# A change to a kernel

A Trainium2 kernel in raw Bass. Each change is traced through the code before it is run; then its result is given, and at the end why.

## The inputs

From the reference program:

~~~python
kernel_name = 'mk_metaformer_d2_conv_nchw256_r4_e4d76e'
~~~

The reference program's inputs, by name, type and shape:

~~~text
x: float32 [8, 64, 24, 24]
L0_conv_w11: float32 [32, 64]
L0_conv_g1: float32 [32]
L0_conv_b1: float32 [32]
L0_conv_m1: float32 [32]
L0_conv_v1: float32 [32]
L0_conv_w12: float32 [64, 496]
L0_conv_g2: float32 [64]
L0_conv_b2: float32 [64]
L0_conv_m2: float32 [64]
L0_conv_v2: float32 [64]
L0_conv_wfc: float32 [64, 128]
L0_conv_bfc: float32 [64]
L0_ffn_Wr: float32 [64, 8]
L0_ffn_br: float32 [8]
L0_ffn_W1: float32 [8, 64, 128]
L0_ffn_b1: float32 [8, 128]
L0_ffn_W2: float32 [8, 128, 64]
L0_ffn_b2: float32 [8, 64]
L0_ffn_gamma: float32 [64]
L0_ffn_beta: float32 [64]
L1_conv_w: float32 [64, 64, 3, 3]
L1_ffn_Wg: float32 [64, 8]
L1_ffn_bg: float32 [8]
L1_ffn_W1: float32 [8, 64, 256]
L1_ffn_b1: float32 [8, 256]
L1_ffn_W2: float32 [8, 256, 64]
L1_ffn_b2: float32 [8, 64]
~~~

## The kernel

This version passes the check below. Parts that the changes do not touch are left out, as marked.

~~~python
from contextlib import ExitStack
import numpy as np
import concourse.bass as bass
from concourse import mybir
BATCH, CH, HT, WD = 8, 64, 24, 24
PIX = HT * WD
MID = 32
EXP = 8
F0 = 128
F1 = 256
HID = F1 // 128
PAIRS = BATCH // 2
COLS = PAIRS * PIX
BANK = 384
TILE = 128
NT = COLS // TILE
NCH = COLS // BANK
CT = BANK // TILE
GROUPS = 2
GCH = NCH // GROUPS
GCOLS = COLS // GROUPS
GTILES = NT // GROUPS
GN = 2 * GTILES
PIECES = 4
PIECE = BANK // PIECES
HALFPIX = PIX // 2
ROWS = HT // 2
GT = 4
TAPS = 9
PADW = WD + 2
PADN = (HT + 2) * PADW
CAPACITY = -(-BATCH * PIX * 5 // (4 * EXP))
UNITS = EXP * HID
TEAM = 2
TEAMS = EXP // TEAM
BLOCKS = F1 // 64
F32 = mybir.dt.float32
F32R = mybir.dt.float32r
I32 = mybir.dt.int32
ALU = mybir.AluOpType
ACT = mybir.ActivationFunctionType
AX = mybir.AxisListType.X
EARLY = {
    "center": 128, "piece_mean": 4 * 32, "bn1": 4, "bn2": 4, "bfc": 1, "piece_rows": 4 * 128, "w11": 128,
    "l1_sum": 4 * 32, "w12": GT * CH, "half_rows": 4 * 128, "wfcy": 128, "wfcx": 128, "ident": 128,
    "turned": GT * 128,
}
MIX0 = {
    "wr": EXP, "br": EXP, "iota": EXP, "eye8": 8, "diag": 16, "half": BATCH,
    "ones8": 128, "b2": CH, "gamma": 1, "beta": 1, "w1": EXP * F0, "w2b1": EXP * (CH + 1),
}
LATE = {
# ... lines 53 to 55 left out
def places(table):
    out, at = {}, 0
    for name, n in table.items():
        out[name] = (at, at + n)
        at += n
    return out, at
def chunk(c):
    return slice(c * BANK, (c + 1) * BANK)
def tiles(c):
    return range(CT * c, CT * (c + 1))
def chunks_for(p):
    return -(-(p + 1) * PIX // BANK)
def chunks_under(q):
    return -(-(SPANS[q][0] + SPANS[q][1]) // BANK)
def images_for(c):
    return -(-(c + 1) * BANK // PIX)
def images_in(c):
    return c * BANK // PIX
def pieces(c):
    out, a = [], c * BANK
    while a < (c + 1) * BANK:
        p, y0 = a // PIX, a % PIX // WD
        ny = min(HT - y0, ((c + 1) * BANK - a) // WD)
        out.append((p, y0, ny))
        a += ny * WD
    return out
RT_SUM, RT_L1, RT_SOFT1, RT_PICKED, RT_L2, RT_IDX, RT_DIFF, RT_WD, RT_WB, RT_WDT, RT_B2 = 1, 3, 5, 11, 12, 13, 15, 21, 22, 23, 24
GT_LOGITS, GT_APART, GT_ALL = 1, 9, 18
GATE_PIECES = 4
FAR = 3e38
SPANS = [(0, 512), (512, 512), (1024, 512), (1536, 512), (2048, 256)]
STEPS = len(SPANS) * TEAMS * BLOCKS
RING = 2
HELD = 4
BOTH_FROM = 7
GATE_LOADS = [[(0, 2), (2, 4), (4, 8)]] + [[(0, 8)]] * (len(SPANS) - 1)
LN_BANK = [[6, 7, 5, 0, 1, 6], [7, 6, 7, 6, 7, 5]]
BATCHES = [[[0], [1, 2], [3, 4, 5]], [[0, 1, 2], [3, 4], [5]]] + [[[0, 1, 2], [3, 4, 5]]] * 3
ROWS_AT = [0, 3, 6, 6, 6]
SUMS_BANK = [[6, 7, 0], [7, 7, 5]]
AMP_BANK = [2, 3]
Y_BANK = [4, 0]
FC_BANK = [5, 1]
SLOTS = 8
TURNED_BANK = [5, 7]
GROUP_BANK = [0, 6]
CONV_PAIR = [1, 2, 1, 2, 3, 3, 3, 3]
LOGIT_BANK = [3, 6]
TURN_BANK = [[4, 5, 4], [7, 6, 7]]
def batch_of(i, c):
    return next(b for b, cs in enumerate(BATCHES[i]) if c in cs)
def sums_bank(i, b):
    return SUMS_BANK[i][b] if i < 2 else ln_bank(i, BATCHES[i][b][1])
def same_bank(i, c):
    return max([k for k in range(c) if ln_bank(i, k) == ln_bank(i, c)], default=None)
def ln_bank(i, c):
    return LN_BANK[i][c] if i < 2 else GROUP_BANK[c // GCH] + (c % GCH + i) % 2
# ... lines 113 to 121 left out
RAMP = [("center", 0, 0), ("center", 0, 1), ("moments", 0, 0), ("root", 0, 0), ("center", 0, 2), ("moments", 0, 1), ("moments", 0, 2),
# ... lines 123 to 125 left out
SHIFTED_AT = -2
SHIFTED_STEP = 0.5
# ... lines 128 to 162 left out
NORM_AT = {
# ... lines 164 to 168 left out
PARTS = {2: False, 3: True, 4: False}
GATE_AT = {
# ... lines 171 to 174 left out
def norm(i, g):
    at = NORM_AT
    out = [(at["root"][0], ("root", i, g))]
    for k in range(GCH):
        for name in ("center", "moments", "spread", "parts")[:4 if PARTS[i] else 3]:
            first, apart = at["center" if name == "moments" else name]
            out.append((first + k * apart, (name, i, GCH * g + k)))
    return out
def gate_steps(g):
    at = GATE_AT
    return ([(at["logits"][0], ("logits", g))] + [(at["gate"][0] + k * at["gate"][1], ("gate", g, k)) for k in range(GATE_PIECES)]
            + [(at["turn"][0] + k * at["turn"][1], ("turn", g, k)) for k in range(3)])
def stages(g):
    return {"norm2": norm(2, g), "norm3": norm(3, g), "conv": [(k, ("conv", 4 * g + k)) for k in range(4)],
            "norm4": norm(4, g), "gate": gate_steps(g)}
def second_mixture():
    at = [(q, g, b) for q in range(len(SPANS)) for g in range(TEAMS) for b in range(BLOCKS)]
    out = [(n / 2, ("hidden", *at[n])) for n in range(STEPS)] + [(n / 2 + 0.74, ("down", *at[n])) for n in range(STEPS)]
    return sorted(out, key=lambda o: o[0])
# ... lines 194 to 208 left out
SPLIT_AT = -45.9
def plan():
    steps = []
    steps.append((SPLIT_AT, ("split_conv",)))
    for g, table in enumerate((GROUP0, GROUP1)):
        for name, todo in stages(g).items():
            first, scale = table[name]
            steps += [(first + scale * at, step) for at, step in todo]
    steps += [(MIXTURE0_AT + MIXTURE0_APART * k, step) for k, step in enumerate(first_mixture([2, 3]))]
    steps += second_mixture()
    return first_stages() + first_mixture([0, 1]) + [step for _, step in sorted(steps, key=lambda o: o[0])]
ORDER = {}
def order(engine):
    return plan()
def build(nc, x, early_in, mix0_in, late_in, gates_hbm, out):
    at_e, n_e = places(EARLY)
# ... lines 225 to 227 left out
    with ctx:
        def sb(name, shape, dt=F32):
            return ctx.enter_context(nc.sbuf_tensor(name, shape, dt))
        def sem(name):
            return ctx.enter_context(nc.semaphore(name))
        early = sb("early", [128, n_e])
        mix0 = sb("mix0", [128, n_m])
        late = sb("late", [128, n_l])
        def E(name, rows=128):
            return early[0:rows, at_e[name][0]:at_e[name][1]]
        def M(name, rows=128):
            return mix0[0:rows, at_m[name][0]:at_m[name][1]]
        def L(name, rows=128):
            return late[0:rows, at_l[name][0]:at_l[name][1]]
        conv_hl = sb("conv_hl", [128, TAPS, 2, CH], F32R)
        X = sb("X", [128, COLS])
        D = sb("D", [128, COLS])
        Q = sb("Q", [128, COLS])
        N = sb("N", [128, COLS])
        vary = sb("vary", [32 * GCH, PIECE])
        work = sb("work", [32 * GCH, PIECE])
        roots = sb("roots", [32 * GCH, 6, PIECE])
        rows = sb("rows", [32 * GCH, 6 + GROUPS, PIECE])
        fill = sb("fill", [128, 128])
        eps = sb("eps", [128, 2])
        bnw = sb("bnw", [128, 8])
        unread = sb("unread", [128, 1])
        amp = sb("amp", [128, NCH, 2, BANK])
        amp_flat = amp[:, :, :, :].rearrange("p c h n -> p (c h n)")
# ... lines 257 to 290 left out
        PS = ctx.enter_context(nc.psum_tensor("PS", [128, 8, 512], F32))
        def pair(k, n=BANK, lo=0, hi=128):
            return PS[lo:hi, 2 * k:2 * k + 2, 0:n]
        def psum(bank):
            return PS[:, bank, 0:BANK]
        def cols(t, c):
            return t[:, chunk(c)]
        def icols(t, p, lo=0, hi=128):
            return t[lo:hi, p * PIX:(p + 1) * PIX].rearrange("p (j n) -> p j n", j=2)
        def two(t):
            return t.rearrange("p (j n) -> p j n", j=2)
        x_in = [sem(f"x_in{i}") for i in range(PAIRS)]
        first_ld, rows_ld, early_ld, mix0_ld, late_ld = sem("first_ld"), sem("rows_ld"), sem("early_ld"), sem("mix0_ld"), sem("late_ld")
        filled, still, first_x = sem("filled"), sem("still"), sem("first_x")
        bn_a, bn_b = sem("bn_a"), sem("bn_b")
        fold = sem("fold")
        epsset = sem("epsset")
        root = sem("root")
        LN = [{k: sem(f"ln{i}_{k}") for k in
               ("centered", "squared", "copied", "summed", "rooted", "inverted", "spread", "normed", "high", "low")}
              for i in range(5)]
        amp_mm, amp_done = sem("amp_mm"), sem("amp_done")
        moved_in = [sem(f"moved_in{i}") for i in range(SLOTS)]
        moved_sw = [sem(f"moved_sw{i}") for i in range(SLOTS)]
        l1_mm, l1_max, l1_inv, l1_sq, l1_bc = sem("l1_mm"), sem("l1_max"), sem("l1_inv"), sem("l1_sq"), sem("l1_bc")
# ... lines 316 to 332 left out
        def down_bank(m):
            return 6 if m >= BOTH_FROM and m % 2 else 4
        def hid(n, half):
            return h2[n // 2 % 2][:, 2 * (n % 2) + half, :]
        def hidden0_pair(n):
            return (0, 1, 3)[n % 3] if n < 8 else (1, 3)[n % 2]
        ov = out.rearrange("(h p) c y z -> h c p (y z)", h=2)
        xv = x.rearrange("(h p) c y z -> p h c (y z)", h=2)
        def shift_group(queue, landed, c, t, parts):
            n = GT * c + t
            queue.wait_ge(amp_done, 2 * c + 2)
            if n >= SLOTS:
                queue.wait_ge(gram_done, 2 * (n - SLOTS) + 2)
            for s in parts:
                d = shift_of(t, s)
                rows = MID // 2 if d == MID // 2 else MID
                queue.dma_start(moved[MID * s:MID * s + rows, n % SLOTS, :, :], amp[d:d + rows, c, :, :]).then_inc(landed[n % SLOTS], 16)
        block = ctx.enter_context(nc.Block())
        @block.sync
        def _(sp):
            sp.dma_start(early[:, 0:at_e["piece_rows"][0]], early_in[:, 0:at_e["piece_rows"][0]]).then_inc(first_ld, 16)
            for p in range(1, PAIRS):
                sp.dma_start(X[0:64, p * PIX:(p + 1) * PIX], xv[p, 0]).then_inc(x_in[p], 16)
                if p == 1:
                    sp.dma_start(early[:, at_e["piece_rows"][0]:at_e["l1_sum"][0]], early_in[:, at_e["piece_rows"][0]:at_e["l1_sum"][0]]).then_inc(rows_ld, 16)
            sp.dma_start(early[:, at_e["l1_sum"][0]:], early_in[:, at_e["l1_sum"][0]:]).then_inc(early_ld, 16)
            sp.dma_start(mix0[:, :], mix0_in).then_inc(mix0_ld, 16)
            for c in range(NCH):
                for t in range(GT if c else 0):
                    shift_group(sp, moved_in, c, t, (0, 1))
            sp.dma_start(late[:, :], late_in).then_inc(late_ld, 16)
            def gates_to_hbm(g):
                sp.wait_ge(gT_done, 3 * (g + 1))
                dst = gates_hbm[:, GCOLS * g:GCOLS * (g + 1)].rearrange("e (q k n) -> k e q n", q=3, k=3)
                for k in range(3):
                    sp.dma_start(dst[k], gT[32 * k:32 * k + 2 * EXP]).then_inc(gates_out[g], 16)
                sp.wait_ge(gates_out[g], 48)
            def gates_over_channels(q):
                a, n = SPANS[q]
                for k, (e0, e1) in enumerate(GATE_LOADS[q]):
                    for half in range(2):
                        src = gates_hbm[EXP * half + e0:EXP * half + e1, a:a + n].unsqueeze(0).to_broadcast([64, e1 - e0, n])
                        sp.dma_start(gB[q % 2][64 * half:64 * half + 64, e0:e1, 0:n], src).then_inc(gB_in[q][k], 16)
            def store(q):
                a, n = SPANS[q]
                sp.wait_ge(o_add, EXP * (q + 1))
                count = 0
                for p in range(a // PIX, -(-(a + n) // PIX)):
                    lo, hi = max(a, p * PIX), min(a + n, (p + 1) * PIX)
                    for half in range(2):
                        if half == 0 or q < len(SPANS) - 1:
                            sp.dma_start(ov[half][:, p, lo - p * PIX:hi - p * PIX], X[64 * half:64 * half + 64, lo:hi]).then_inc(stored, 16)
                        count += 1
                return count
            gates_to_hbm(0)
            sp.wait_ge(f0_mm, 4 * PAIRS)
            gates_over_channels(0)
            sp.wait_ge(conv_mm, 2 * PAIRS)
            gates_over_channels(1)
            gates_to_hbm(1)
            sent = 0
            for q in range(len(SPANS)):
                if q + 2 < len(SPANS):
                    sp.wait_ge(o_mul, EXP * (q + 1))
                    gates_over_channels(q + 2)
                sent += store(q)
            sp.wait_ge(stored, 16 * sent)
        @block.tensor
        def _(pe):
            spare = [(4, filled, 1)]
            def center(i, c):
# ... lines 404 to 420 left out
                else:
                    g, k = c // GCH, c % GCH
                    if i == 2:
                        pe.wait_ge(f0_res, images_for(c))
                        pe.wait_ge(f0_act, (4 * PAIRS // GROUPS) * (g + 1))
                    if i == 3:
                        pe.wait_ge(x2_done, c + 1)
                    if i == 4:
                        pe.wait_ge(x3_done, images_for(c))
                        if g == 1:
                            pe.wait_ge(conv_a, 4 * GROUPS)
                    if k < 2 and i > 2:
                        pe.wait_ge(LN[i - 1]["normed"], GCH * g + k + 2)
                    if k == 2:
                        pe.wait_ge(LN[i]["squared"], c - 1)
                        pe.wait_ge(LN[i]["copied"], c - 1)
                src = yraw if i == 2 else X
                pe.matmul(psum(ln_bank(i, c)), E("center"), src[:, chunk(c)], start=True, stop=True).then_inc(LN[i]["centered"], 1)
            def unread(n):
                bank, read, count = spare[-1]
                pe.wait_ge(filled, 1)
                pe.wait_ge(read, count)
                for _ in range(n):
                    pe.matmul(PS[:, bank, BANK:BANK + 128], fill[:, :], fill[:, :], start=len(spare) == 1, stop=True, skip_group_check=True)
            def root_(i, b):
                cs = BATCHES[i][b]
                bank = sums_bank(i, b)
                pe.wait_ge(LN[i]["squared"], cs[-1] + 1)
                for c in cs:
                    if ln_bank(i, c) == bank:
                        pe.wait_ge(LN[i]["copied"], c + 1)
                mean = E("piece_mean").rearrange("p (k m) -> p k m", k=PIECES)
                for k in range(PIECES):
                    for j, c in enumerate(cs):
                        a = c * BANK + k * PIECE
                        mm = pe.matmul(PS[32 * j:32 * j + 32, bank, BANK:BANK + PIECE], mean[:, k], Q[:, a:a + PIECE],
                                       start=k == 0, stop=k == PIECES - 1, skip_group_check=True)
                mm.then_inc(LN[i]["summed"], 1)
            def spread_pieces(i, cs):
                sel = E("piece_rows").rearrange("p (k m) -> p k m", k=PIECES)
                for k in range(PIECES):
                    for c in cs:
                        b = batch_of(i, c)
                        j = 32 * BATCHES[i][b].index(c)
                        mm = pe.matmul(PS[:, ln_bank(i, c), k * PIECE:(k + 1) * PIECE], sel[j:j + 32, k],
                                       rows[j:j + 32, ROWS_AT[i] + b, :], start=True, stop=True, skip_group_check=True)
                        if k == PIECES - 1:
                            mm.then_inc(LN[i]["spread"], 1)
            def spread(i, c):
                b = batch_of(i, c)
                cs = BATCHES[i][b]
                j = cs.index(c)
                if j % 2 == 1 and ln_bank(i, c) != ln_bank(i, c - 1):
                    return
                pe.wait_ge(rows_ld, 16)
                pe.wait_ge(LN[i]["inverted"], b + 1)
                pe.wait_ge(LN[i]["copied"], cs[-1] + 1)
                k = same_bank(i, c)
                if k in cs:
                    pe.wait_ge(LN[i]["normed"], k + 1)
                beside = j % 2 == 0 and c + 1 in cs and ln_bank(i, c) != ln_bank(i, c + 1)
                spread_pieces(i, [c, c + 1] if beside else [c])
            def amplify(c):
                pe.wait_ge(rows_ld, 16)
                pe.wait_ge(LN[0]["normed"], c + 1)
                if c > 0:
                    pe.wait_ge(amp_done, 2 * c)
                    pe.wait_ge(l1_max, c)
                for half in range(2):
                    q = slice(64 * half, 64 * half + 64)
                    pe.matmul(psum(AMP_BANK[half]), E("w11")[q], N[q, chunk(c)], start=True, stop=True).then_inc(amp_mm, 1)
            def l1(c):
                pe.wait_ge(early_ld, 16)
                pe.wait_ge(amp_done, 2 * c + 2)
                w = E("l1_sum").rearrange("p (k m) -> p k m", k=PIECES)
                for half in range(2):
                    for k in range(PIECES):
                        mm = pe.matmul(PS[32 * k:32 * k + 32, AMP_BANK[0], BANK:BANK + PIECE], w[:, half], amp[:, c, half, k * PIECE:(k + 1) * PIECE],
                                       start=half == 0, stop=half == 1, skip_group_check=True)
                mm.then_inc(l1_mm, 1)
                if c == NCH - 1:
                    spare.append((AMP_BANK[0], l1_max, NCH))
            def turned(t):
                pe.wait_ge(early_ld, 16)
                pe.wait_ge(amp_done, 2)
                pe.wait_ge(LN[0]["normed"], 3)
                w = E("turned").rearrange("p (t m) -> p t m", t=GT)[:, t]
                for half in range(2):
                    if t:
                        pe.wait_ge(gram_done, 2 * (t - 1) + half + 1)
                    pe.matmul(psum(TURNED_BANK[half]), w, amp[:, 0, half, :], start=True, stop=True).then_inc(turned_mm, 1)
            def products(c, t):
                pe.wait_ge(gram_done, 8 * c + 2 * t + 2)
# ... lines 514 to 537 left out
            def fc(c):
                pe.wait_ge(y_act, c + 1)
                pe.matmul(psum(FC_BANK[c % 2]), E("wfcx"), N[:, chunk(c)], start=True, stop=False)
                pe.matmul(psum(FC_BANK[c % 2]), E("wfcy"), yraw[:, chunk(c)], start=False, stop=True).then_inc(fc_mm, 1)
            def route_logits():
                pe.wait_ge(mix0_ld, 16)
                pe.wait_ge(rt, RT_SUM)
                for a in range(2):
                    mm = pe.matmul(PS[0:8, 4, 0:8], msum[:, a, :], M("wr"), start=a == 0, stop=a == 1)
                mm.then_inc(rt_pe, 1)
            def route_loads():
                pe.wait_ge(rt, RT_SOFT1)
                pe.matmul(PS[0:8, 4, 8:16], M("ones8", 8)[:, 0:8], r8[:, 4, :], start=True, stop=True).then_inc(rt_pe, 1)
            def route_picks():
                pe.wait_ge(rt, RT_PICKED)
                pe.matmul(PS[:, 4, 16:32], M("ones8", 8), pickd[:, 0, :, :].rearrange("p b c -> p (b c)"),
                          start=True, stop=True).then_inc(rt_pe, 1)
            def weights():
                pe.wait_ge(rt, RT_WD)
                pe.matmul(PS[:, 5, 32:48], M("ones8", 8), pickd[:, 1, :, :].rearrange("p b c -> p (b c)"),
                          start=True, stop=True)
                pe.matmul(PS[0:8, 5, 0:8], r8[:, 14, :], M("eye8", 8), start=True, stop=True,
                          skip_group_check=True).then_inc(rt_pe, 1)
            def bias():
                pe.wait_ge(rt, RT_WDT)
                for half in range(2):
                    mm = pe.matmul(PS[64 * half:64 * half + 64, 5, 16:16 + PAIRS], M("b2", 8), wdT[:, PAIRS * half:PAIRS * half + PAIRS],
                                   start=True, stop=True, skip_group_check=True)
                mm.then_inc(rt_pe, 1)
# ... lines 567 to 628 left out
            def logits(g):
                pe.wait_ge(late_ld, 16)
                pe.wait_ge(conv_a, 4 * (g + 1))
                pe.wait_ge(LN[4]["normed"], GCH * (g + 1))
                for t in range(GTILES * g, GTILES * (g + 1)):
                    n = 2 * (t - GTILES * g)
                    mm = pe.matmul(PS[:, LOGIT_BANK[g], EXP * n:EXP * (n + 2)], N[:, t * TILE:(t + 1) * TILE], L("wg"), start=True, stop=True)
                mm.then_inc(lg_mm, 1)
            def turn(g, q):
                pe.wait_ge(gt, GT_ALL * (g + 1))
                if q == 2:
                    pe.wait_ge(gT_done, 3 * g + 1)
                for k in range(3):
                    t = 3 * q + k
                    mm = pe.matmul(PS[32 * k:32 * k + 32, TURN_BANK[g][q], 0:TILE], gw_flat[:, 2 * EXP * t:2 * EXP * (t + 2)], E("ident"),
                                   start=True, stop=True, skip_group_check=True)
                mm.then_inc(gT_mm, 1)
                if TURN_BANK[g][q] == 4:
                    spare.append((4, gT_done, 3 * g + q + 1))
# ... lines 648 to 665 left out
            def down(q, g, b):
# ... lines 667 to 680 left out
                for r in range(TEAM):
                    rows = slice(64 * r, 64 * r + 64)
                    for half in range(2):
                        mm = pe.matmul(PS[64 * half:64 * half + 64, down_bank(m) + r, 0:w], L("w2")[rows, u:u + CH],
                                       hid(n, half)[rows, 0:w], start=b == 0, stop=b == BLOCKS - 1, skip_group_check=True)
                mm.then_inc(f1_out, 1)
            part = {"center": center, "root": root_, "spread": spread, "amplify": amplify, "l1": l1, "turned": turned,
                    "products": products, "spread_l1": spread_l1, "fc": fc, "route_logits": route_logits, "route_loads": route_loads,
# ... lines 689 to 695 left out
        def _(act):
            def load_table(function):
                act.activation(unread[:, :], eps[:, 0:1], function)
            def constants():
                for p in range(PAIRS):
                    act.dma_start(X[64:128, p * PIX:(p + 1) * PIX], xv[p, 1]).then_inc(x_in[p], 16)
                act.wait_ge(epsset, 1)
                load_table(ACT.Sqrt)
                act.wait_ge(first_ld, 16)
                act.activation(bnw[:, 0:1], E("bn1")[:, 3:4], ACT.Sqrt, bias=eps[:, 1:2]).then_inc(bn_a, 1)
                act.activation(bnw[:, 4:5], E("bn2")[:, 3:4], ACT.Sqrt, bias=eps[:, 1:2]).then_inc(bn_a, 1)
            def split_conv():
                act.wait_ge(late_ld, 16)
                act.activation(conv_hl[:, :, 0, :], L("conv").rearrange("p (t o) -> p t o", t=TAPS), ACT.Copy).then_inc(conv_w, 1)
            def moments(i, c):
                act.wait_ge(LN[i]["centered"], c + 1)
                act.activation(cols(Q, c), psum(ln_bank(i, c)), ACT.Square).then_inc(LN[i]["squared"], 1)
                act.activation(cols(D, c), psum(ln_bank(i, c)), ACT.Copy).then_inc(LN[i]["copied"], 1)
            def root_(i, b):
                if i < 2:
                    n = 32 * len(BATCHES[i][b])
                    act.wait_ge(LN[i]["summed"], b + 1)
                    act.activation(roots[0:n, ROWS_AT[i] + b, :], PS[0:n, sums_bank(i, b), BANK:BANK + PIECE], ACT.Sqrt,
                                   bias=eps[0:n, i:i + 1]).then_inc(LN[i]["rooted"], 1)
                    if (i, b) == (1, 2):
                        load_table(ACT.Exp)
            def parts(i, c):
                if i != 3:
                    return
                act.wait_ge(LN[i]["normed"], c + 1)
                act.wait_ge(img0, 1)
                for p, y0, ny in pieces(c):
                    a = p * PIX + y0 * WD
                    for half in range(2):
                        q = slice(64 * half, 64 * half + 64)
                        iv = img[q, PAIRS * half + p, :].rearrange("p (y z) -> p y z", z=PADW)
                        last = act.activation(iv[:, 1 + y0:1 + y0 + ny, 1:1 + WD],
                                              N[q, a:a + ny * WD].rearrange("p (y z) -> p y z", z=WD), ACT.Copy)
                last.then_inc(LN[i]["high"], 1)
            def amplify(c):
                act.wait_ge(fold, 2)
                for half in range(2):
                    act.wait_ge(amp_mm, 2 * c + half + 1)
                    act.activation(amp[:, c, half, :], psum(AMP_BANK[half]), ACT.Relu, bias=bnw[:, 3:4],
                                   scale=bnw[:, 2:3]).then_inc(amp_done, 1)
            def l1(c):
                act.wait_ge(l1_inv, c + 1)
                act.activation(rl1sq[:, c % 2, :], rl1sq[:, c % 2, :], ACT.Square).then_inc(l1_sq, 1)
            def products(c, t):
                if t == GT - 1:
                    act.wait_ge(y_mm, GT * (c + 1))
                    act.activation(cols(yraw, c), psum(Y_BANK[c % 2]), ACT.Copy).then_inc(y_copied, 1)
            def fc(c):
                act.wait_ge(y_scaled, c + 1)
                act.activation(cols(yraw, c), cols(yraw, c), ACT.Relu, bias=bnw[:, 7:8], scale=bnw[:, 6:7]).then_inc(y_act, 1)
            def router():
                act.wait_ge(rt, RT_L1)
                act.activation(r8[:, 3, :], r8[:, 0, :], ACT.Exp, bias=r8[:, 1, 0:1], accum_out=r8[:, 2, 0:1]).then_inc(rt_act, 1)
                act.wait_ge(rt, RT_L2)
                act.activation(r8[:, 7, :], r8[:, 6, :], ACT.Exp, accum_out=r8[:, 2, 1:2]).then_inc(rt_act, 1)
                load_table(ACT.Gelu)
                act.wait_ge(rt, RT_DIFF)
                act.activation(r8[:, 12, 1:2], r8[:, 12, 0:1], ACT.Tanh, scale=0.5).then_inc(rt_act, 1)
            def select(p):
                act.wait_ge(rt, RT_IDX)
                w2b1 = M("w2b1").rearrange("p (e n) -> p e n", e=EXP)
                for half in range(2):
                    b = PAIRS * half + p
                    for k in range(2):
                        n = 2 * (2 * p + half) + k
                        e = act.value_load(picki[0:1, 2 * b + k:2 * b + k + 1], min_val=0, max_val=EXP - 1)
                        act.activation(w2b1sel[:, n, :], w2b1[:, bass.ds(e, 1), :], ACT.Copy).then_inc(sel_b1, 1)
            def select_scaled(p):
                for half in range(2):
                    b = PAIRS * half + p
                    for k in range(2):
                        n = 2 * (2 * p + half) + k
                        act.wait_ge(sel_b1, n + 1)
                        act.wait_ge(rt, RT_WB)
                        wk = pickb[:, 2 * b + k:2 * b + k + 1]
                        act.activation(w2sel[:, b, k, :], w2b1sel[:, n, 0:CH], ACT.Copy, scale=wk).then_inc(sel_w2, 1)
            def hidden0(n):
                p, k, half = n // 4, n // 2 % 2, n % 2
                act.wait_ge(f0_mm, n + 1)
                act.wait_ge((sel_b1, sel_b1p)[p // 2], 2 * (2 * (p % 2) + half) + k + 1)
                if n >= 4:
                    act.wait_ge(f0_out, 2 * (p - 1) + k + 1)
                act.activation(two(h0[:, 2 * k + half, :]), pair(hidden0_pair(n), HALFPIX), ACT.Gelu,
                               bias=w2b1sel[:, 2 * (2 * p + half) + k, CH:CH + 1]).then_inc(f0_act, 1)
            def conv(n):
                p, half = n // 2, n % 2
                act.wait_ge(conv_mm, n + 1)
                act.activation(icols(clow, p, 64 * half, 64 * half + 64),
                               pair(CONV_PAIR[n], HALFPIX, 64 - 64 * half, 128 - 64 * half), ACT.Copy,
                               scale=1.0 / TAPS).then_inc(conv_low, 1)
            def gate(g, k):
                if k == 2:
                    act.wait_ge(gt, GT_ALL * g + GT_APART)
                    act.activation(apart[:, 1, :], apart[:, 0, :], ACT.Tanh, scale=0.5).then_inc(gt_act, 1)
            def hidden(q, g, b):
                n = (TEAMS * q + g) * BLOCKS + b
                w = SPANS[q][1]
                act.wait_ge(late_ld, 16)
                if n < HELD:
                    act.wait_ge(f0_out, 2 * PAIRS)
                else:
                    act.wait_ge(f1_out, n - HELD + 1)
                for half in range(2):
                    act.wait_ge(f1_mm, 2 * n + half + 1)
                    act.activation(hid(n, half)[:, 0:w], PS[:, 2 * (n % RING) + half, 0:w], ACT.Gelu,
                                   bias=L("b1")[:, BLOCKS * g + b:BLOCKS * g + b + 1]).then_inc(f1_act, 1)
# ... lines 807 to 813 left out
            a, n = SPANS[-1]
            act.wait_ge(o_add, EXP * len(SPANS))
            act.dma_start(ov[1][:, PAIRS - 1, a - (PAIRS - 1) * PIX:], X[64:128, a:a + n]).then_inc(stored, 16)
        @block.gpsimd
        def _(pool):
            pool.dma_start(X[0:64, 0:PIX], xv[0, 0]).then_inc(first_x, 16)
            last = moved[MID * 3:MID * 4, :, :, :].rearrange("p (r t) h n -> p t r (h n)", t=GT)
            pool.memset(last[:, GT - 1], 0.0).then_inc(still, 1)
            pool.wait_ge(still, 1)
            pool.memset(img[:, :, :].bitcast(F32).rearrange("p b n -> p (b n)"), 0.0).then_inc(img0, 1)
            for c in range(1, NCH):
                for t in range(GT):
                    shift_group(pool, moved_sw, c, t, (2, 3))
            pool.wait_ge(img0, 1)
            pool.wait_ge(mix0_ld, 16)
            pool.wait_ge(rt, RT_IDX)
            for p in range(PAIRS):
                b = PAIRS + p
                w1 = M("w1").rearrange("p (e f) -> p e f", e=EXP)
                for k in range(2):
                    e = pool.value_load(picki[0:1, 2 * b + k:2 * b + k + 1], min_val=0, max_val=EXP - 1)
                    pool.tensor_copy(w1sel[64:128, p, k, :], w1[64:128, bass.ds(e, 1), :]).then_inc(sel_w1p, 1)
            pool.wait_ge(sel_w1p, 2 * PAIRS)
            w2b1 = M("w2b1").rearrange("p (e n) -> p e n", e=EXP)
            for p in range(PAIRS // 2, PAIRS):
                for half in range(2):
                    b = PAIRS * half + p
                    for k in range(2):
                        n = 2 * (2 * (p - PAIRS // 2) + half) + k
                        e = pool.value_load(picki[0:1, 2 * b + k:2 * b + k + 1], min_val=0, max_val=EXP - 1)
                        pool.tensor_copy(w2b1sel[:, 2 * PAIRS + n, :], w2b1[:, bass.ds(e, 1), :]).then_inc(sel_b1p, 1)
                        pool.wait_ge(sel_b1p, n + 1)
                        pool.wait_ge(rt, RT_WB)
                        wk = pickb[:, 2 * b + k:2 * b + k + 1]
                        pool.tensor_scalar(w2sel[:, b, k, :], w2b1sel[:, 2 * PAIRS + n, 0:CH], wk, None, ALU.mult).then_inc(sel_w2p, 1)
        @block.vector
        def _(ve):
            ve.memset(eps[:, 0:1], 1e-6)
            ve.memset(eps[:, 1:2], 1e-5).then_inc(epsset, 1)
            ve.memset(fill[:, :], 0.0).then_inc(filled, 1)
            step = {}
            def then(ins, s=rt):
                ins.then_inc(s, 1)
                step[s.name] = step.get(s.name, 0) + 1
                ve.wait_ge(s, step[s.name])
            def constants():
                ve.wait_ge(first_ld, 16)
                ve.wait_ge(bn_a, 2)
                for k, name in enumerate(("bn1", "bn2")):
                    g, b, m = (E(name)[:, q:q + 1] for q in range(3))
                    o = 4 * k
                    ve.reciprocal(bnw[:, o + 1:o + 2], bnw[:, o:o + 1]).then_inc(bn_b, 1)
                    ve.wait_ge(bn_b, 3 * k + 1)
                    ve.tensor_tensor(bnw[:, o + 2:o + 3], bnw[:, o + 1:o + 2], g, ALU.mult).then_inc(bn_b, 1)
                    ve.wait_ge(bn_b, 3 * k + 2)
                    ve.tensor_tensor(bnw[:, o + 1:o + 2], bnw[:, o + 2:o + 3], m, ALU.mult).then_inc(bn_b, 1)
                    ve.wait_ge(bn_b, 3 * k + 3)
                    ve.tensor_tensor(bnw[:, o + 3:o + 4], b, bnw[:, o + 1:o + 2], ALU.subtract).then_inc(fold, 1)
            def split_conv():
                ve.wait_ge(conv_w, 1)
                ve.tensor_tensor(conv_hl[:, :, 1, :], L("conv").rearrange("p (t o) -> p t o", t=TAPS),
                                 conv_hl[:, :, 0, :].bitcast(F32), ALU.subtract).then_inc(conv_w, 1)
            def root_(i, b):
                if i < 2:
                    n = 32 * len(BATCHES[i][b])
                    ve.wait_ge(LN[i]["rooted"], b + 1)
                    ve.reciprocal(rows[0:n, ROWS_AT[i] + b, :], roots[0:n, ROWS_AT[i] + b, :]).then_inc(LN[i]["inverted"], 1)
                    return
                y = rows[:, ROWS_AT[i] + b, :]
                ve.wait_ge(LN[i]["summed"], b + 1)
                src = PS[0:32 * GCH, sums_bank(i, b), BANK:BANK + PIECE]
                then(ve.tensor_scalar(vary[:, :], src, 1e-6 if i == 3 else 1e-5, 64 / 9, ALU.add, ALU.mult), root)
                then(ve.tensor_scalar(y.bitcast(I32), vary[:, :].bitcast(I32), -0.5, float(0x5F3759DF), ALU.mult, ALU.add), root)
                then(ve.tensor_tensor(work[:, :], y, y, ALU.mult), root)
                then(ve.scalar_tensor_tensor(out=work[:, :], in0=work[:, :], scalar=-0.5, in1=vary[:, :],
                                             op0=ALU.mult, op1=ALU.mult), root)
                then(ve.scalar_tensor_tensor(out=y, in0=work[:, :], scalar=1.5, in1=y, op0=ALU.add, op1=ALU.mult), root)
                then(ve.tensor_tensor(work[:, :], y, y, ALU.mult), root)
                then(ve.tensor_tensor(work[:, :], work[:, :], vary[:, :], ALU.mult), root)
                then(ve.scalar_tensor_tensor(out=work[:, :], in0=work[:, :], scalar=-10 / 3, in1=work[:, :],
                                             op0=ALU.add, op1=ALU.mult), root)
                last = ve.scalar_tensor_tensor(out=y, in0=work[:, :], scalar=5.0, in1=y, op0=ALU.add, op1=ALU.mult)
                last.then_inc(LN[i]["inverted"], 1)
            def spread(i, c):
                ve.wait_ge(LN[i]["spread"], c + 1)
                ve.wait_ge(LN[i]["copied"], c + 1)
                if i == 2:
                    ve.scalar_tensor_tensor(out=cols(N, c), in0=psum(ln_bank(i, c)), scalar=M("gamma"), in1=cols(D, c),
                                            op0=ALU.mult, op1=ALU.mult).then_inc(LN[2]["normed"], 1)
                    ve.wait_ge(LN[2]["normed"], c + 1)
                    ve.scalar_tensor_tensor(out=cols(X, c), in0=cols(N, c), scalar=M("beta"), in1=cols(X, c),
                                            op0=ALU.add, op1=ALU.add).then_inc(x2_done, 1)
                elif i == 1:
                    for p, y0, ny in pieces(c):
                        a, n = p * PIX + y0 * WD, ny * WD
                        k = 0 if y0 == 0 else 1
                        last = ve.scalar_tensor_tensor(out=N[:, a:a + n], in0=PS[:, ln_bank(1, c), a - c * BANK:a - c * BANK + n], scalar=1.0,
                                                       in1=D[:, a:a + n], op0=ALU.mult, op1=ALU.mult, accum_out=imsum[:, k, p:p + 1])
                    last.then_inc(LN[1]["normed"], 1)
                else:
                    ve.tensor_tensor(cols(N, c), psum(ln_bank(i, c)), cols(D, c), ALU.mult).then_inc(LN[i]["normed"], 1)
            def parts(i, c):
                if i != 3:
                    return
                ve.wait_ge(LN[i]["high"], c + 1)
                ve.wait_ge(LN[i]["normed"], c + 1)
                for half in range(2):
                    q = slice(64 * half, 64 * half + 64)
                    o = slice(64 - 64 * half, 128 - 64 * half)
                    for p, y0, ny in pieces(c):
# ... lines 924 to 926 left out
                        last = ve.tensor_tensor(lv[:, 1 + y0:1 + y0 + ny, 1:1 + WD],
                                                N[q, a:a + ny * WD].rearrange("p (y z) -> p y z", z=WD),
                                                hv[:, 1 + y0:1 + y0 + ny, 1:1 + WD].bitcast(F32), ALU.subtract)
                last.then_inc(LN[i]["low"], 1)
            def l1(c):
                ve.wait_ge(l1_mm, c + 1)
                if c > 1:
                    ve.wait_ge(l1_bc, c - 1)
                ve.tensor_scalar(rl1[:, :], PS[0:32 * PIECES, AMP_BANK[0], BANK:BANK + PIECE], 1e-12, None, ALU.max).then_inc(l1_max, 1)
                ve.wait_ge(l1_max, c + 1)
                q = rl1sq[:, c % 2, :]
                ve.reciprocal(q, rl1[:, :]).then_inc(l1_inv, 1)
# ... lines 939 to 953 left out
            def spread_l1(c):
                ve.wait_ge(y_copied, c + 1)
                ve.wait_ge(l1_bc, c + 1)
                ve.tensor_tensor(cols(yraw, c), psum(FC_BANK[c % 2]), cols(yraw, c), ALU.mult).then_inc(y_scaled, 1)
            def fc(c):
                ve.wait_ge(fc_mm, c + 1)
                ve.scalar_tensor_tensor(out=cols(X, c), in0=psum(FC_BANK[c % 2]), scalar=E("bfc"), in1=cols(X, c),
                                        op0=ALU.add, op1=ALU.add).then_inc(x1_done, 1)
# ... lines 962 to 1019 left out
            def pick_w1(b):
                w1 = M("w1").rearrange("p (e f) -> p e f", e=EXP)
                ve.wait_ge(mix0_ld, 16)
                for k in range(2):
                    e = ve.value_load(picki[0:1, 2 * b + k:2 * b + k + 1], min_val=0, max_val=EXP - 1)
                    ve.tensor_copy(w1sel[0:64, b, k, :], w1[0:64, bass.ds(e, 1), :]).then_inc(sel_w1, 1)
            def down0(p, k):
                if k == 1:
                    ve.wait_ge(f0_out, 2 * p + 2)
                    ve.scalar_tensor_tensor(out=icols(yraw, p), in0=pair(2, HALFPIX), scalar=b2sel[:, p:p + 1],
                                            in1=icols(N, p), op0=ALU.add, op1=ALU.add).then_inc(f0_res, 1)
            def conv(n):
                p, half = n // 2, n % 2
                q = (64 * half, 64 * half + 64)
                ve.wait_ge(conv_low, n + 1)
                ve.scalar_tensor_tensor(out=icols(clow, p, *q), in0=pair(CONV_PAIR[n], HALFPIX, *q), scalar=1.0 / TAPS,
                                        in1=icols(clow, p, *q), op0=ALU.mult, op1=ALU.add).then_inc(conv_a, 1)
                if half == 1:
                    ve.wait_ge(conv_a, 2 * p + 2)
                    ve.tensor_tensor(icols(X, p), icols(X, p), icols(clow, p), ALU.add).then_inc(x3_done, 1)
# ... lines 1040 to 1077 left out
            def turn(g, q):
                n = 3 * g + q
                if g and q == 0:
                    ve.wait_ge(gates_out[0], 48)
                ve.wait_ge(gT_mm, n + 1)
                ve.tensor_copy(gT[:, q, :], PS[0:96, TURN_BANK[g][q], 0:TILE]).then_inc(gT_done, 1)
# ... lines 1084 to 1110 left out
def halves(a):
    return np.concatenate([a, a], axis=0)
def column(v):
    return np.reshape(v, (-1, 1))
def blockdiag(a):
    out = np.zeros((128, 128), np.float32)
    out[0:64, 0:64] = a
    out[64:128, 64:128] = a
    return out
def pack(table, parts):
    at, n = places(table)
    out = np.zeros((128, n), np.float32)
    for name, (a, b) in at.items():
        part = np.asarray(parts[name])
        part = part.reshape(part.shape[0], -1)
        out[0:part.shape[0], a:b] = part
    return out
def shift_of(t, s):
    return GT * t + s + 1
def gram_weights(w12):
    first, second = np.triu_indices(MID, k=1)
    number = np.zeros((MID, MID), np.int64)
    number[first, second] = np.arange(len(first))
    out = np.zeros((128, GT, CH), np.float32)
    for t in range(GT):
        for s in range(4):
            d = shift_of(t, s)
            for i in range(MID if d < MID // 2 else MID // 2):
                j = (i + d) % MID
                out[MID * s + i, t] = w12[:, number[min(i, j), max(i, j)]]
    return out
def packed(v):
    piece_mean = np.zeros((2, 64, PIECES, 32), np.float32)
    piece_rows = np.zeros((4, 32, PIECES, 2, 64), np.float32)
    for k in range(PIECES):
        for half in range(2):
            piece_mean[half, :, k, 2 * k + half] = 1 / CH
            piece_rows[:, 2 * k + half, k, half, :] = 1
    l1_sum = np.zeros((128, PIECES, 32), np.float32)
    half_rows = np.zeros((4, 32, PIECES, 2, 64), np.float32)
    for k in range(PIECES):
        l1_sum[:, k, k] = MID / 128
        for half in range(2):
            half_rows[k, half, k, half, :] = 1
# ... lines 1155 to 1160 left out
    wg[0, :, 0] = wg[1, :, 1] = v["L1_ffn_Wg"]
    diag = np.zeros((8, BATCH, 2), np.float32)
    diag[np.arange(8), np.arange(8)] = 1
    early = pack(EARLY, {
        "center": blockdiag(np.eye(CH, dtype=np.float32) - np.float32(1 / CH)),
        "piece_mean": np.reshape(piece_mean, (128, -1)),
        "piece_rows": np.reshape(piece_rows, (128, -1)),
        "ident": np.eye(128, dtype=np.float32),
        "turned": turned,
        "w11": halves(np.concatenate([v["L0_conv_w11"].T] * 4, axis=1)),
        "bn1": np.concatenate([np.stack([v[f"L0_conv_{q}1"] for q in "gbmv"], axis=1)] * 4, axis=0),
        "bn2": halves(np.stack([v[f"L0_conv_{q}2"] for q in "gbmv"], axis=1)),
        "bfc": halves(column(v["L0_conv_bfc"])),
# ... lines 1174 to 1204 left out
def kernel(**inputs):
    import concourse.bacc as bacc
    from concourse.bass_utils import run_bass_kernel_spmd
    v = {name: np.asarray(a) for name, a in inputs.items()}
    early, mix0, late = packed(v)
    arrays = {"x_in": np.ascontiguousarray(v["x"]), "early_in": early, "mix0_in": mix0, "late_in": late}
    nc = bacc.Bacc("TRN2", target_bir_lowering=False, num_devices=1)
    aps = [nc.dram_tensor(name, a.shape, F32, kind="ExternalInput").ap() for name, a in arrays.items()]
    out = nc.dram_tensor("out", (BATCH, CH, HT, WD), F32, kind="ExternalOutput").ap()
    gates_hbm = nc.dram_tensor("gates_hbm", (2 * EXP, COLS), F32, kind="Internal").ap()
    build(nc, *aps, gates_hbm, out)
    return run_bass_kernel_spmd(nc, [arrays], core_ids=[0]).results[0]["out"]
~~~

## The check

Each version is built for the chip and then run in the instruction-level simulator with its race detector on. The run must end, and the outputs must be finite and agree with the reference within bounds. A version can fail by a data race, a semaphore race, a deadlock, NaN or inf, wrong values, a read of memory that it has not written, or a refusal by the build. The simulator fills memory that was never written with NaN and refuses most reads of bytes that still belong to an earlier tile.

## Change 1, to the kernel above

~~~diff
--- before.py
+++ after.py
@@ -23,6 +23,8 @@
 GN = 2 * GTILES
 PIECES = 4
 PIECE = BANK // PIECES
+STATS = 3
+STAT = BANK // STATS
 HALFPIX = PIX // 2
 ROWS = HT // 2
 GT = 4
@@ -41,7 +43,7 @@
 ACT = mybir.ActivationFunctionType
 AX = mybir.AxisListType.X
 EARLY = {
-    "center": 128, "piece_mean": 4 * 32, "bn1": 4, "bn2": 4, "bfc": 1, "piece_rows": 4 * 128, "w11": 128,
+    "center": 128, "piece_mean": STATS * 32, "bn1": 4, "bn2": 4, "bfc": 1, "stat_rows": STATS * 128, "stat_low": 1, "w11": 128,
     "l1_sum": 4 * 32, "w12": GT * CH, "half_rows": 4 * 128, "wfcy": 128, "wfcx": 128, "ident": 128,
     "turned": GT * 128,
 }
@@ -244,10 +246,12 @@
         D = sb("D", [128, COLS])
         Q = sb("Q", [128, COLS])
         N = sb("N", [128, COLS])
-        vary = sb("vary", [32 * GCH, PIECE])
-        work = sb("work", [32 * GCH, PIECE])
-        roots = sb("roots", [32 * GCH, 6, PIECE])
-        rows = sb("rows", [32 * GCH, 6 + GROUPS, PIECE])
+        vary = sb("vary", [32 * GCH, STAT])
+        work = sb("work", [32 * GCH, STAT])
+        roots = sb("roots", [32 * GCH, 6 + GROUPS, STAT])
+        high = sb("high", [32 * GCH, STAT], F32R)
+        rows = sb("rows", [32 * GCH, 6 + GROUPS, STAT], F32R)
+        stat_sel = sb("stat_sel", [32 * GCH, GCH, STATS, 128], F32R)
         fill = sb("fill", [128, 128])
         eps = sb("eps", [128, 2])
         bnw = sb("bnw", [128, 8])
@@ -306,6 +310,7 @@
         fold = sem("fold")
         epsset = sem("epsset")
         root = sem("root")
+        rows_zero, sel_zero, sel_done = sem("rows_zero"), sem("sel_zero"), sem("sel_done")
         LN = [{k: sem(f"ln{i}_{k}") for k in
                ("centered", "squared", "copied", "summed", "rooted", "inverted", "spread", "normed", "high", "low")}
               for i in range(5)]
@@ -350,11 +355,11 @@
         block = ctx.enter_context(nc.Block())
         @block.sync
         def _(sp):
-            sp.dma_start(early[:, 0:at_e["piece_rows"][0]], early_in[:, 0:at_e["piece_rows"][0]]).then_inc(first_ld, 16)
+            sp.dma_start(early[:, 0:at_e["stat_rows"][0]], early_in[:, 0:at_e["stat_rows"][0]]).then_inc(first_ld, 16)
             for p in range(1, PAIRS):
                 sp.dma_start(X[0:64, p * PIX:(p + 1) * PIX], xv[p, 0]).then_inc(x_in[p], 16)
                 if p == 1:
-                    sp.dma_start(early[:, at_e["piece_rows"][0]:at_e["l1_sum"][0]], early_in[:, at_e["piece_rows"][0]:at_e["l1_sum"][0]]).then_inc(rows_ld, 16)
+                    sp.dma_start(early[:, at_e["stat_rows"][0]:at_e["l1_sum"][0]], early_in[:, at_e["stat_rows"][0]:at_e["l1_sum"][0]]).then_inc(rows_ld, 16)
             sp.dma_start(early[:, at_e["l1_sum"][0]:], early_in[:, at_e["l1_sum"][0]:]).then_inc(early_ld, 16)
             sp.dma_start(mix0[:, :], mix0_in).then_inc(mix0_ld, 16)
             for c in range(NCH):
@@ -449,37 +454,28 @@
                 for c in cs:
                     if ln_bank(i, c) == bank:
                         pe.wait_ge(LN[i]["copied"], c + 1)
-                mean = E("piece_mean").rearrange("p (k m) -> p k m", k=PIECES)
-                for k in range(PIECES):
+                mean = E("piece_mean").rearrange("p (k m) -> p k m", k=STATS)
+                for k in range(STATS):
                     for j, c in enumerate(cs):
-                        a = c * BANK + k * PIECE
-                        mm = pe.matmul(PS[32 * j:32 * j + 32, bank, BANK:BANK + PIECE], mean[:, k], Q[:, a:a + PIECE],
-                                       start=k == 0, stop=k == PIECES - 1, skip_group_check=True)
+                        a = c * BANK + k * STAT
+                        mm = pe.matmul(PS[32 * j:32 * j + 32, bank, BANK:BANK + STAT], mean[:, k], Q[:, a:a + STAT],
+                                       start=k == 0, stop=k == STATS - 1, skip_group_check=True)
                 mm.then_inc(LN[i]["summed"], 1)
-            def spread_pieces(i, cs):
-                sel = E("piece_rows").rearrange("p (k m) -> p k m", k=PIECES)
-                for k in range(PIECES):
-                    for c in cs:
-                        b = batch_of(i, c)
-                        j = 32 * BATCHES[i][b].index(c)
-                        mm = pe.matmul(PS[:, ln_bank(i, c), k * PIECE:(k + 1) * PIECE], sel[j:j + 32, k],
-                                       rows[j:j + 32, ROWS_AT[i] + b, :], start=True, stop=True, skip_group_check=True)
-                        if k == PIECES - 1:
-                            mm.then_inc(LN[i]["spread"], 1)
             def spread(i, c):
                 b = batch_of(i, c)
                 cs = BATCHES[i][b]
-                j = cs.index(c)
-                if j % 2 == 1 and ln_bank(i, c) != ln_bank(i, c - 1):
-                    return
-                pe.wait_ge(rows_ld, 16)
+                if (i, c) == (0, 0):
+                    pe.wait_ge(rows_zero, 1)
+                    pe.wait_ge(sel_done, GCH)
                 pe.wait_ge(LN[i]["inverted"], b + 1)
                 pe.wait_ge(LN[i]["copied"], cs[-1] + 1)
                 k = same_bank(i, c)
                 if k in cs:
                     pe.wait_ge(LN[i]["normed"], k + 1)
-                beside = j % 2 == 0 and c + 1 in cs and ln_bank(i, c) != ln_bank(i, c + 1)
-                spread_pieces(i, [c, c + 1] if beside else [c])
+                for k in range(STATS):
+                    mm = pe.matmul(PS[:, ln_bank(i, c), k * STAT:(k + 1) * STAT], stat_sel[:, cs.index(c), k],
+                                   rows[:, ROWS_AT[i] + b, :], start=True, stop=True, skip_group_check=True)
+                mm.then_inc(LN[i]["spread"], 1)
             def amplify(c):
                 pe.wait_ge(rows_ld, 16)
                 pe.wait_ge(LN[0]["normed"], c + 1)
@@ -715,7 +711,7 @@
                 if i < 2:
                     n = 32 * len(BATCHES[i][b])
                     act.wait_ge(LN[i]["summed"], b + 1)
-                    act.activation(roots[0:n, ROWS_AT[i] + b, :], PS[0:n, sums_bank(i, b), BANK:BANK + PIECE], ACT.Sqrt,
+                    act.activation(roots[0:n, ROWS_AT[i] + b, :], PS[0:n, sums_bank(i, b), BANK:BANK + STAT], ACT.Sqrt,
                                    bias=eps[0:n, i:i + 1]).then_inc(LN[i]["rooted"], 1)
                     if (i, b) == (1, 2):
                         load_table(ACT.Exp)
@@ -817,6 +813,12 @@
         @block.gpsimd
         def _(pool):
             pool.dma_start(X[0:64, 0:PIX], xv[0, 0]).then_inc(first_x, 16)
+            pool.memset(stat_sel[:, :, :, :].bitcast(F32), 0.0).then_inc(sel_zero, 1)
+            pool.wait_ge(sel_zero, 1)
+            pool.wait_ge(rows_ld, 16)
+            for j in range(GCH):
+                one = slice(32 * j, 32 * j + 32)
+                pool.tensor_copy(stat_sel[one, j], E("stat_rows")[one].rearrange("p (k m) -> p k m", k=STATS)).then_inc(sel_done, 1)
             last = moved[MID * 3:MID * 4, :, :, :].rearrange("p (r t) h n -> p t r (h n)", t=GT)
             pool.memset(last[:, GT - 1], 0.0).then_inc(still, 1)
             pool.wait_ge(still, 1)
@@ -851,6 +853,8 @@
             ve.memset(eps[:, 0:1], 1e-6)
             ve.memset(eps[:, 1:2], 1e-5).then_inc(epsset, 1)
             ve.memset(fill[:, :], 0.0).then_inc(filled, 1)
+            ve.memset(rows[:, :, :].bitcast(F32), 0.0).then_inc(rows_zero, 1)
+            ve.wait_ge(rows_zero, 1)
             step = {}
             def then(ins, s=rt):
                 ins.then_inc(s, 1)
@@ -874,14 +878,15 @@
                 ve.tensor_tensor(conv_hl[:, :, 1, :], L("conv").rearrange("p (t o) -> p t o", t=TAPS),
                                  conv_hl[:, :, 0, :].bitcast(F32), ALU.subtract).then_inc(conv_w, 1)
             def root_(i, b):
+                n = 32 * len(BATCHES[i][b])
+                y = roots[0:n, ROWS_AT[i] + b, :]
                 if i < 2:
-                    n = 32 * len(BATCHES[i][b])
                     ve.wait_ge(LN[i]["rooted"], b + 1)
-                    ve.reciprocal(rows[0:n, ROWS_AT[i] + b, :], roots[0:n, ROWS_AT[i] + b, :]).then_inc(LN[i]["inverted"], 1)
+                    then(ve.reciprocal(y, y), root)
+                    high_and_low(i, b, n, y)
                     return
-                y = rows[:, ROWS_AT[i] + b, :]
                 ve.wait_ge(LN[i]["summed"], b + 1)
-                src = PS[0:32 * GCH, sums_bank(i, b), BANK:BANK + PIECE]
+                src = PS[0:32 * GCH, sums_bank(i, b), BANK:BANK + STAT]
                 then(ve.tensor_scalar(vary[:, :], src, 1e-6 if i == 3 else 1e-5, 64 / 9, ALU.add, ALU.mult), root)
                 then(ve.tensor_scalar(y.bitcast(I32), vary[:, :].bitcast(I32), -0.5, float(0x5F3759DF), ALU.mult, ALU.add), root)
                 then(ve.tensor_tensor(work[:, :], y, y, ALU.mult), root)
@@ -892,8 +897,11 @@
                 then(ve.tensor_tensor(work[:, :], work[:, :], vary[:, :], ALU.mult), root)
                 then(ve.scalar_tensor_tensor(out=work[:, :], in0=work[:, :], scalar=-10 / 3, in1=work[:, :],
                                              op0=ALU.add, op1=ALU.mult), root)
-                last = ve.scalar_tensor_tensor(out=y, in0=work[:, :], scalar=5.0, in1=y, op0=ALU.add, op1=ALU.mult)
-                last.then_inc(LN[i]["inverted"], 1)
+                then(ve.scalar_tensor_tensor(out=y, in0=work[:, :], scalar=5.0, in1=y, op0=ALU.add, op1=ALU.mult), root)
+                high_and_low(i, b, n, y)
+            def high_and_low(i, b, n, y):
+                then(ve.tensor_scalar(high[0:n], y, E("stat_low")[0:n], None, ALU.mult), root)
+                ve.tensor_tensor(rows[0:n, ROWS_AT[i] + b, :], y, high[0:n].bitcast(F32), ALU.subtract).then_inc(LN[i]["inverted"], 1)
             def spread(i, c):
                 ve.wait_ge(LN[i]["spread"], c + 1)
                 ve.wait_ge(LN[i]["copied"], c + 1)
@@ -1140,12 +1148,12 @@
                 out[MID * s + i, t] = w12[:, number[min(i, j), max(i, j)]]
     return out
 def packed(v):
-    piece_mean = np.zeros((2, 64, PIECES, 32), np.float32)
-    piece_rows = np.zeros((4, 32, PIECES, 2, 64), np.float32)
-    for k in range(PIECES):
+    piece_mean = np.zeros((2, 64, STATS, 2, 16), np.float32)
+    stat_rows = np.zeros((4, 2, 16, STATS, 2, 64), np.float32)
+    for k in range(STATS):
         for half in range(2):
-            piece_mean[half, :, k, 2 * k + half] = 1 / CH
-            piece_rows[:, 2 * k + half, k, half, :] = 1
+            piece_mean[half, :, k, :, 2 * k + half] = 1 / CH
+            stat_rows[:, :, 2 * k + half, k, half, :] = 1
     l1_sum = np.zeros((128, PIECES, 32), np.float32)
     half_rows = np.zeros((4, 32, PIECES, 2, 64), np.float32)
     for k in range(PIECES):
@@ -1164,7 +1172,8 @@
     early = pack(EARLY, {
         "center": blockdiag(np.eye(CH, dtype=np.float32) - np.float32(1 / CH)),
         "piece_mean": np.reshape(piece_mean, (128, -1)),
-        "piece_rows": np.reshape(piece_rows, (128, -1)),
+        "stat_rows": np.reshape(stat_rows, (128, -1)),
+        "stat_low": np.reshape(np.repeat([[0, 1]] * 4, 16), (128, 1)).astype(np.float32),
         "ident": np.eye(128, dtype=np.float32),
         "turned": turned,
         "w11": halves(np.concatenate([v["L0_conv_w11"].T] * 4, axis=1)),
~~~

### Trace

1. The hunks in order.
 - Constants: STATS = 3, STAT = 384/3 = 128.
 - EARLY: piece_mean is 96 columns, piece_rows becomes stat_rows (384 columns), and the one-column stat_low is new, between stat_rows and w11.
 - SBUF: vary, work, roots and rows are resized, rows becomes F32R, high and stat_sel are new.
 - Semaphores: rows_zero, sel_zero, sel_done.
 - SP: the first two early loads are now split at stat_rows.
 - PE root_: three pieces of 128 columns into columns 384:512. PE spread: one chunk per call, 96 contraction rows, waits changed. spread_pieces is removed.
 - ACT root_: reads 128 columns.
 - Pool: stat_sel is cleared, then filled by three copies.
 - DVE: rows is cleared; root_ writes roots and then calls high_and_low.
 - Host: packing of piece_mean, stat_rows and stat_low.

2. Do the shapes fit PSUM? BANK + STAT = 512, the exact end of a 2 KiB fp32 bank. Spread writes k*128 to (k+1)*128 for k = 0, 1, 2, so columns 0:384. The sums go to 32*j for j up to 2, partitions 0:96. All lie inside the bank.

3. Accumulation flags in root_: for k = 0 each j starts its own quadrant with start=True, and k = 1, 2 accumulate. Clearing is per bank and quadrant, so j = 1 does not disturb j = 0. Clearing touches bits, not data, so centered data already in columns 0:384 stays. The spread matmuls all have start=True and none accumulates, which is sound as well.

4. Host layout. piece_mean[half, :, k, :, 2k+half] = 1/64 flattens to 32 output rows as (2, 16): rows 2k+half and 16+2k+half both get the mean. For k = 2, half = 1 the index is 5, below 16. stat_rows sets the same two rows to 1 for piece k and channels of half. stat_low is np.repeat of 0,1,0,1,... by 16: 16 zeros, 16 ones, four times, 128 values. The upper sixteen rows of each block therefore have stat_low = 1.

5. Arithmetic. Where stat_low = 0, high = 0 and rows = y rounded to F32R. Where stat_low = 1, high = rounded y and rows = y minus it. The selection adds both rows, giving back y to near fp32. Unused rows have zero variance, so Sqrt of eps and its reciprocal are finite, and their selector entries are zero. The values hold, provided that stat_low has been loaded.

6. Is the unwritten part of rows ever contracted? For i = 0, b = 0, n = 32, and the matmul reads rows[:, 0, :] over 96 partitions. The DVE memset covers all of rows, and PE waits `rows_zero` 1 at (0, 0). The zero selectors make rows 32:96 contribute 0. stat_sel is memset, Pool waits sel_zero, then three copies each increment sel_done; PE waits for GCH = 3. Closed by `pe.wait_ge(sel_done, GCH)`.

7. Pool copies cross-core? Slices 0:32, 32:64, 64:96 overwrite memset bytes after the sem wait, and the source waits `rows_ld` 16. Pool touches only SBUF. Each copy has source and destination on the same partitions. Closed.

8. Slots: ROWS_AT = 0, 3, 6, 6, 6, with b up to 2 for i = 0 and 1 and up to 1 later. The highest index is 7, and roots and rows each have 8. ACT writes roots[0:n], DVE takes its reciprocal in place after `rooted`, with then() waiting before high reads it. high is also waited before rows is formed. The last instruction increments inverted, which PE waits for.

9. Spread's removed parts. The old code skipped the second chunk of a pair and issued both together; now each call increments `spread` once. For i = 0, b = 2, cs = [3, 4, 5], banks 0, 1, 6: each call waits inverted 3 and copied 6. Banks do not repeat there. For i = 1, b = 0, banks 7, 6, 7: chunk 2 waits normed 1, because same_bank gives 0. Increments stay in chunk order. The inner k shadows the outer k only after its use.

10. The removed wait is `pe.wait_ge(rows_ld, 16)`. PE no longer reads early for the selector; it reads stat_sel, which is ordered through Pool's rows_ld wait. PE is covered. But who covers the new reader of the same load on DVE?

11. DVE reads `E("stat_low")[0:n]` in high_and_low. Order in EARLY: center 128, piece_mean 96, bn1 4, bn2 4, bfc 1, so stat_rows starts at 233 and ends at 617. stat_low is column 617, w11 is 618 to 746, l1_sum starts at 746. The first load covers 0:233 and increments first_ld. The second covers 233:746 and increments rows_ld. Column 617 therefore arrives with rows_ld.

12. Which waits precede the DVE read at (0, 0)? Printed: `first_ld` 16, `bn_a` 2 and the `bn_b` waits in constants, `rows_zero` 1, `rooted` 1, then root. None names rows_ld. Could it be transitive? rooted 1 comes from ACT after summed 1; summed 1 comes from PE after squared 1 and copied 1; those come from ACT after centered 1. These chains lead to first_ld and the X loads. RAMP puts center (0,1) before root (0,0), and that chunk covers columns 384:768, images 0 and 1, so at most x_in[1] may be waited for. The image loads of center are in left-out lines.

13. Does x_in[1] order rows_ld? SP issues rows_ld's DMA after the x_in[1] load, so even that completion says nothing about a later DMA. The Trainium skill's DMA page also states that only the full completion count tells that data has landed. PE's remaining rows_ld wait is in amplify, after normed 1, which itself needs the DVE result. Pool's wait reaches PE through sel_done in spread (0, 0), and PE's next increment, `spread` 1, comes after `inverted` 1, that is after the read of stat_low. So neither can order the first read.

14. Could a left-out DVE line wait on rows_ld? Those lines are unchanged, and the earlier DVE code had no visible use for anything in that load: bn1, bn2 and bfc come with first_ld. The left-out lines of first_stages could not be inspected, but the first stages printed in RAMP reach root (0, 0) almost at once.

15. Remaining places. SBUF growth is stat_sel 4608 bytes, roots 1792, rows 1024, high 512, vary and work 256, less 508 in early: about 7.5 KiB. The total cannot be formed from the printed declarations. Reuse of high by the next call on DVE comes after a waited reciprocal or root chain, so it is behind the last read. F32R operands are written by rounding instructions or as zeros through bitcast(F32), as img is.

16. Weighing: the only fault found is the unordered DVE read of early column 617 against the DMA that writes it. It is certain in the order relation whatever the timing. If the DMA is late, the bytes would also be unwritten. The forecast is a data race at the first high_and_low.

Verdict before the run: it fails with a data race (chance of passing: 6 in 100).

### Result

The version failed with a data race.

~~~text
RaceCondition: Single-core race (core 0)
READ(early) without proper synchronization with prior op WRITE(early) that updates rows_ld to 16, but this READ only waited on rows_ld >= 0. The prior op is SDMA packets on HWDGE queue of SP (qSPDynamicHW) engines 0,1,2,3,4,5,6,7,8,9,10,11,12,13,14,15 (#2 on engine 0).
Prior Instruction I-54 :  SP DMACopy out=[dt.float32@early_set+233:[[2538, 128], [1, 513]]] in=[dt.float32@early_in_set+233:[[2538, 128], [1, 513]]] queue=qSPDynamicHW mode=Copy oob_is_err=True cce_op=AluOpType.bypass single_packet=False ant_dge_precooked=True  update:S[rows_ld]+=16
Current Instruction I-3569 : DVE TensorScalarPtr wait:S[root]>=1 out=[dt.float32r@high_set:[[128, 32], [1, 128]]] in=[dt.float32@roots_set:[[1024, 32], [1, 128]], dt.float32@early_set+617:[[2538, 32], [1, 1]]] op0=AluOpType.mult reverse0=False op1=AluOpType.bypass reverse1=False apply_transpose=False is_tensor_scalar_addr=False is_scalar_tensor_tensor=False is_tensor_tensor_scan=False negate_second_output=False  update:S[root]++1
~~~

## Trying a fix

Steps 11 to 13 found this fault: the message pairs the `rows_ld` DMA over `early` from column 233 with the DVE read of column 617, stat_low, in `high_and_low`. A repair can put `rows_ld` 16 before that read. Waiting in `high_and_low` covers every caller without relying on left-out order.

~~~diff
--- before.py
+++ after.py
@@ -901,4 +901,5 @@
                 high_and_low(i, b, n, y)
             def high_and_low(i, b, n, y):
+                ve.wait_ge(rows_ld, 16)
                 then(ve.tensor_scalar(high[0:n], y, E("stat_low")[0:n], None, ALU.mult), root)
                 ve.tensor_tensor(rows[0:n, ROWS_AT[i] + b, :], y, high[0:n].bitcast(F32), ALU.subtract).then_inc(LN[i]["inverted"], 1)
~~~

DVE now waits for the full count before each stat_low read. SP issues that load without waiting on DVE, and nothing else increments `rows_ld`, so the wait itself closes no cycle. A hidden risk is the removed pairing in PE's `spread`: `center` for i > 2 waits for `normed` of the next chunk, and the left-out order might put it before that chunk's spread. Accuracy and SBUF space look sufficient, so passing is likely. Chance of passing: 84 in 100.

The patched version passed the check.

The run confirms that this wait closes the race and that no deadlock appears, including the one feared from the removed pairing in PE's `spread`, where the forecast guessed at left-out order; the patched version was not run on a chip. The patch cures the fault. Only the first call needs the wait; later ones repeat a count already reached. A single wait before DVE's first `root_` would serve too.

## Why change 1 failed

A reader is ordered behind a DMA by a wait for the full count of that DMA's own semaphore, as the Trainium skill's DMA page has it, and a wait on another engine helps only if it leads to the reader. Before the change, the visible DVE reads of `early` lay in the first load, behind `first_ld`, and PE read `piece_rows` behind its own `rows_ld` wait. On a chip stale bytes could be taken.

The trace in hindsight. The forecast was right, and by the real cause; step 11 decided it, and steps 12 and 13 removed the indirect orders.

Recounted: columns 233, 617, 618 and 746, and slot 7 as the highest index, all hold. One figure in step 15 is false: `early` shrinks by 32 columns in `piece_mean` and 128 in the selector and gains one for `stat_low`, so by 159 columns or 636 bytes, not 508. The growth is 8192 - 636 = 7556 bytes, about 7.4 KiB rather than 7.5. The verdict does not rest on it. Step 13 also places PE's `rows_ld` wait wrongly: in `amplify`, `pe.wait_ge(rows_ld, 16)` stands before the wait for `normed`, not after it. That the call comes after `spread` (0, 0), and so after `inverted` 1, rests on left-out lines; the failing run shows that this wait does not order the read.

Steps 12 and 14 leaned on left-out lines, the image waits of `center` and the DVE parts of the first stages; the failing run settles that none of them orders this read behind `rows_ld`. The SBUF total in step 15 is settled too, since the build went through. The pass of the patched version bears out the rest of the trace's weighing, that this was the only fault the check finds.

To carry over. When a change adds a column to a packed table loaded in several DMAs, compute which load carries it and check that each engine reading it waits for that load's semaphore before its first read, either itself or through another engine whose wait for that load leads to the read.
